# A change to a kernel

A Trainium2 kernel in raw Bass. Each change is traced through the code before it is run; then its result is given, and at the end why.

## The inputs

From the reference program:

~~~python
kernel_name = 'mk_conv_preact_d4_conv_nchw128_c5f77c'
~~~

The reference program's inputs, by name, type and shape:

~~~text
x: float32 [8, 128, 56, 56]
L0_conv_W_qkv: float32 [128, 384]
L0_conv_b_qkv: float32 [384]
L0_conv_lepe_w: float32 [128, 1, 3, 3]
L0_conv_lepe_b: float32 [128]
L0_conv_W_o: float32 [128, 128]
L0_conv_b_o: float32 [128]
L1_conv_gamma: float32 [128]
L1_conv_beta: float32 [128]
L1_conv_w_in: float32 [256, 128]
L1_conv_b_in: float32 [256]
L1_conv_w_ih: float32 [512, 256]
L1_conv_b_ih: float32 [512]
L1_conv_w_hh: float32 [512, 512]
L1_conv_b_hh: float32 [512]
L1_conv_w_out: float32 [128, 512]
L1_conv_b_out: float32 [128]
L2_conv_w3: float32 [128, 128, 3, 3]
L2_conv_w1: float32 [128, 128]
L2_conv_b: float32 [128, 128]
L3_conv_w1: float32 [128, 128, 3, 3]
L3_conv_w2: float32 [128, 128, 3, 3]
L3_conv_gamma1: float32 [128]
L3_conv_beta1: float32 [128]
L3_conv_mean1: float32 [128]
L3_conv_var1: float32 [128]
L3_conv_gamma2: float32 [128]
L3_conv_beta2: float32 [128]
L3_conv_mean2: float32 [128]
L3_conv_var2: float32 [128]
~~~

## The kernel

This version passes the check below. Parts that the changes do not touch are left out, as marked.

~~~python
import concourse.bass as bass
from concourse import mybir
from contextlib import ExitStack
F32 = mybir.dt.float32
F32R = mybir.dt.float32r
U32 = mybir.dt.uint32
ACT = mybir.ActivationFunctionType
ALU = mybir.AluOpType
AXX = mybir.AxisListType.X
B, C, H, W = 8, 128, 56, 56
HW = H * W
ROWS = 8
BLK = ROWS * W
NBLK = H // ROWS
GROUP = 4
GN_EPS = 1e-5
NWIN = 7
WIN = H // NWIN
P2 = NWIN * NWIN
W2 = WIN * WIN
HEADS = 8
HD = C // HEADS
TOPK = 4
# ... lines 24 to 29 stand in the diff
L = HW // SEG
WARM = 56
COLS = B * SEG
# ... lines 33 to 41 left out
def rsqrt_vector(e, r, v, tmp, done, d0):
# ... lines 43 to 45 left out
    e.tensor_tensor(tmp, v, r, ALU.mult).then_inc(done, 1)
    e.wait_ge(done, d0 + 2)
    e.tensor_tensor(tmp, tmp, r, ALU.mult).then_inc(done, 1)
    e.wait_ge(done, d0 + 3)
    e.tensor_scalar(tmp, tmp, -0.5, 1.5, ALU.mult, ALU.add).then_inc(done, 1)
# ... lines 51 to 53 left out
def rnn(nc, mk, a, X, bank, A, Bb, gn_tensor, gn_vector, gn_scalar, x1_dram, g_dram, s_gd, s_mvw, passed):
    CH = 2 * COLS
    with ExitStack() as ctx:
        sb, _, sem = mk(ctx)
# ... lines 58 to 69 left out
        pin = [sb(f"w_in_{k}", [C, RIN], F32R) for k in ("hi", "lo")]
        pih = [sb(f"w_ih_{k}", [128, NI, RH], F32R) for k in ("hi", "lo")]
        pout = [sb(f"w_out_{k}", [128, NH, C], F32R) for k in ("hi", "lo")]
        xa = sb("xa", [C, 2, COLS])
        xp = [sb(f"xa_{k}", [C, 2, 2, COLS], F32R) for k in ("hi", "lo")]
        tz = sb("tz", [128, 2, NI, CH])
        inp = sb("inp", [128, NI, CH])
        ip = [sb(f"inp_{k}", [128, 2, NI, CH], F32R) for k in ("hi", "lo")]
        h = sb("h", [128, 4, NH, COLS])
        hp = [sb(f"h_{k}", [128, 4, NH, COLS], F32R) for k in ("hi", "lo")]
# ... lines 80 to 107 left out
        def pre_product(pe, I, q):
# ... lines 109 to 111 left out
            for i in range(NI):
                ins = split_product(pe, bank[4 + q][:, i * CH:(i + 1) * CH], [w[:, i * 128:(i + 1) * 128] for w in pin],
                                    x, True, True)
            ins.then_inc(s_pre, 1)
        def y_product(pe, Y, q):
            pe.wait_ge(s_yd, Y + 1)
            pe.wait_ge(s_sp, Y * 2 + 6)
            for k in range(NH):
                ins = split_product(pe, bank[6 + q][:, 0:CH], [w[:, k, :] for w in pout],
                                    [v[:, 2 * q:2 * q + 2, k, :] for v in hp], k == 0, k == NH - 1)
            ins.then_inc(s_y, 1)
        def gates(pe, P, I, q, save):
            pe.wait_ge(s_inp, I + 3)
            for m in range(NH):
                pe.wait_ge(s_h, P * 8 + m + 1)
                for i in range(NI):
                    ins = split_product(pe, bank[m][:, 0:CH], [w[:, i, m * 128:(m + 1) * 128] for w in pih],
# ... lines 129 to 131 left out
        def step(pe, P, q, tt, prev, saved=None, restored=None, started=None):
            for m in range(NH):
# ... lines 134 to 137 left out
                for k in range(NH):
# ... lines 139 to 142 left out
                    ins = pe.matmul(bank[m][:, tt * COLS:(tt + 1) * COLS], w_hh[:, k, m * 128:(m + 1) * 128],
# ... lines 144 to 146 left out
        def tensor_pair(pe, P, I, q, y=None, more=True, save=False, seeded=None):
# ... lines 148 to 178 left out
        def scalar_pair(act, P, I, q, Y=None, more=True, kept=False):
# ... lines 180 to 222 left out
        def vector_pair(dve, P, I, q, tok, y=None, more=2):
# ... lines 224 to 540 left out
BORDERS = 4
def zero_border(e, pad, done):
    for edge in (0, H + 1):
        e.memset(pad[:, :, edge, :].bitcast(F32), 0.0).then_inc(done, 1)
    for edge in (0, W + 1):
        e.memset(pad[:, :, 1:1 + H, edge:edge + 1].bitcast(F32), 0.0).then_inc(done, 1)
RB = 14
NRB = H // RB
TW = W // 2
PART = RB * W
PROD = RB * TW
# ... lines 552 to 556 left out
def split_points(dve, raw, tmp, u_hi, u_lo, done, d0):
    w = raw.rearrange("p (y x) c -> p y x c", y=3)
    even, both = tmp[:, 0:384].rearrange("p (y c) -> p y c", y=3), tmp[:, 384:1152].rearrange("p (y e c) -> p y e c", y=3, e=2)
    hi, lo = (u[:].rearrange("p (y s) c -> p y s c", y=3) for u in (u_hi, u_lo))
# ... lines 561 to 573 left out
def masked_conv(nc, mk, a, X, bank, A, Bb, gn_tensor, gn_vector, gn_scalar, s_gd, s_bst, s_mvw, image_stats, passed):
    NQ = NRB * B
    with ExitStack() as ctx:
        sb, _, sem = mk(ctx)
        w3 = sb("w3", [C, 9, C])
        w1 = sb("w1", [C, C])
        on, off = sb("on_grid", [C, C]), sb("off_grid", [C, C])
# ... lines 581 to 597 left out
        with nc.Block() as block:
# ... lines 599 to 604 left out
            def _(pool):
                def lo(q):
# ... lines 607 to 625 left out
            def _(act):
# ... lines 627 to 634 left out
                def hi(q):
# ... lines 636 to 662 left out
            def _(dve):
# ... lines 664 to 702 left out
                def part_stats(q):
                    n, b = divmod(q, NRB)
                    dve.wait_ge(s_x, q + 1)
                    for h in range(2):
                        ins = dve.bn_stats(stats[:, 2 * b + h, :], X[:, q * PART + h * PROD:q * PART + (h + 1) * PROD])
# ... lines 708 to 726 left out
            def _(pe):
                gn_tensor(pe, 1)
                pe.wait_ge(s_u, SPLIT_STEPS)
                for q in range(NQ):
# ... lines 731 to 734 left out
                    for j in ORDER:
                        for dy in range(3):
                            k = dy * 4 + SLOT[j]
                            at = slice(dy * TW, dy * TW + PROD)
                            ins = split_product(pe, bank[4 * (q % 2) + j][:, 0:PROD], (u_hi[:, k, :], u_lo[:, k, :]),
                                                (v[:, q % 3, 0, SLOT[j], at], v[:, q % 3, 1, SLOT[j], at]), dy == 0, dy == 2)
                        ins.then_inc(s_m, 1)
def conv_pair(nc, mk, a, X, bank, A, Bb, gn_tensor, gn_vector, gn_scalar, xblk, passed, s_gd, out):
    NQ = 2 * NRB * B
    with ExitStack() as ctx:
        sb, _, sem = mk(ctx)
# ... lines 746 to 750 left out
        u = [[sb(f"u{i}_{k}", [C, 12, C], F32R) for k in ("hi", "lo")] for i in (1, 2)]
# ... lines 752 to 776 left out
        with nc.Block() as block:
# ... lines 778 to 790 left out
            def _(pool):
# ... lines 792 to 796 left out
                def lo(q):
# ... lines 798 to 809 left out
            def _(act):
# ... lines 811 to 820 left out
                def hi(q):
# ... lines 822 to 931 left out
            def _(pe):
                gn_tensor(pe, 2)
                pe.wait_ge(s_u, SPLIT_STEPS)
                for q in range(NQ):
# ... lines 936 to 942 left out
                    for j in ORDER:
                        for dy in range(3):
                            k = dy * 4 + SLOT[j]
                            at = slice(dy * TW, dy * TW + PROD)
                            ins = split_product(pe, bank[4 * (q % 2) + j][:, 0:PROD], (u[i][0][:, k, :], u[i][1][:, k, :]),
                                                (v[:, q % 3, 0, SLOT[j], at], v[:, q % 3, 1, SLOT[j], at]), dy == 0, dy == 2)
                        ins.then_inc(s_m, 1)
def program(nc, a, out, last_stage=4):
    root = ExitStack()
    with root:
        def mk(ctx):
            def sb(n, s, d=F32):
                return ctx.enter_context(nc.sbuf_tensor(n, s, d))
            def ps(n, s, d=F32):
                return ctx.enter_context(nc.psum_tensor(n, s, d))
            def sem(n):
                return ctx.enter_context(nc.semaphore(n))
            return sb, ps, sem
        sb, psm, sem = mk(root)
# ... lines 962 to 967 stand in the diff
        s_w4 = sem("group_matrix_loaded")
        X = sb("X", [C, B * HW + L])
        bank = [psm(f"bank{i}", [128, 512]) for i in range(8)]
# ... lines 971 to 983 left out
        def passed(e):
            e.sem_inc(s_passed, 1)
# ... lines 986 to 1011 left out
        def image_stats(e, n, done, stats=bn):
# ... lines 1013 to 1016 left out
            e.tensor_copy(mv[:, bass.ds(n, 1), :], mv1[:].unsqueeze(1)).then_inc(s_mvw, 1)
        def xblk(n, b):
            return X[:, bass.ds(n * HW + b * BLK, BLK)]
        with ExitStack() as c0:
# ... lines 1021 to 1026 left out
            im, iv, ir, it = (inorm[:, i:i + 1] for i in range(2, 6))
            s_w = sem("weights_loaded")
            s_padz = sem("pads_zero")
# ... lines 1030 to 1036 stand in the diff
            s_lg = sem("logits_product")
            s_tk = sem("topk_steps")
            s_row = sem("routes_ready")
            s_kg, s_vg = sem("keys_gathered"), [sem(f"values_gathered{i}") for i in range(3)]
            s_S = sem("scores_product")
            s_mx, s_ex, s_rd = sem("score_max"), sem("exp_done"), sem("sum_reciprocal")
            s_nP, s_nF = sem("probs_normalised"), sem("first_probs_normalised")
# ... lines 1044 to 1056 stand in the diff
            eoq, bq = sb("eo_scaled", [C, 2]), sb("bq_even_odd", [C, 2])
            b64 = sb("bias_sums", [C, 2])
            xsum = sb("window_sum", [C, P2])
            ident = sb("ident", [C, C])
# ... lines 1061 to 1067 stand in the diff
            lg = sb("lg", [P2, P2])
            m8 = sb("m8", [P2, 8])
            ix = sb("ix", [P2, 8], U32)
# ... lines 1071 to 1074 left out
            PT = sb("PT", [C, 2, PAIRS * 2 * C])
            xb = PT[:, 0, 0:2 * BLK].rearrange("p (s k) -> p s k", s=2)
            nmx = sb("nmx", [C, 2, PAIRS])
# ... lines 1078 to 1098 stand in the diff
                    skip_runtime_bounds_check_because="positions among P2 values")[1]
            def input_stats(dve, m, b):
                dve.bn_stats(bni[:, b, :], xblk(m, b)).then_inc(s_ib, 1)
            def input_aggregate(dve, m):
                dve.wait_ge(s_ib, m * NBLK + NBLK)
                passed(dve)
# ... lines 1105 to 1108 left out
            def input_mean(dve, m):
# ... lines 1110 to 1113 left out
                dve.tensor_tensor(it, mi[:, 0:1], im, ALU.subtract).then_inc(s_id, 1)
                dve.wait_ge(s_id, d0 + 2)
                dve.scalar_tensor_tensor(iv, it, it, mi[:, 1:2], ALU.mult, ALU.add).then_inc(s_id, 1)
# ... lines 1117 to 1125 left out
            def input_scale(dve, m):
                d0 = m * IN_DVE
                dve.wait_ge(s_ir, m + 1)
                rsqrt_vector(dve, ir, iv, it, s_id, d0 + 4)
                dve.scalar_tensor_tensor(it, im, -1.0, ir, ALU.mult, ALU.mult).then_inc(s_id, 1)
# ... lines 1131 to 1136 stand in the diff
                e.dma_start(vg[64 * (r % 2):64 * (r % 2) + 64, slot, r // 2, :],
                            v_dram[bass.ds(source, 1)].rearrange("u k c -> (u k) c")).then_inc(s_vg[slot], 16)
            with nc.Block() as block:
                @block.sync
                def _(sp):
# ... lines 1142 to 1147 stand in the diff
                                     (vec[:, 5:6], a["b_q"])):
# ... lines 1149 to 1162 stand in the diff
                        passed(sp)
                        sp.wait_ge(s_Tc, (n * P2) * 2 + 1)
                        passed(sp)
                        sp.dma_start(row[0:1, :], ix[:, 0:TOPK]).then_inc(s_row, 16)
                        sp.wait_ge(s_vst[0], n * (STORED * 4) + STORED * 4 + 16)
                        passed(sp)
                        sp.wait_ge(s_vst[1], n * (STORED * 3) + STORED * 3 + 16)
# ... lines 1170 to 1175 stand in the diff
                            idx = routes(sp, w)
                            sp.wait_ge(s_O, n * P2 + w + 1)
# ... lines 1178 to 1187 stand in the diff
                                     X[:, bass.ds(n * HW, HW)]).then_inc(s_bak, 16)
# ... lines 1189 to 1205 stand in the diff
                        pool.wait_ge(s_k, n * NBLK + NBLK)
                        passed(pool)
                        def window(w, par):
                            pool.wait_ge(s_S, (n * P2 + w) * PAIRS)
                            passed(pool)
                            for r, i in enumerate(routes(pool, w)):
                                ins = pool.tensor_copy(kg[:, par, r * W2:(r + 1) * W2], kT[:, bass.ds(i * W2, W2)])
                            ins.then_inc(s_kg, 1)
                        def norm_first(w, par):
                            for i, pairs in enumerate((slice(0, 2), slice(2, 3))):
# ... lines 1216 to 1232 left out
                    pool.wait_ge(s_S, (B * P2 + 1) * PAIRS)
                @block.scalar
                def _(act):
                    def evac_act(act, n, b):
                        par = b % 2
                        act.wait_ge(s_pq, n * NBLK + b + 1)
                        act.wait_ge(s_S, n * P2 * PAIRS + PAIRS)
                        for i in range(2):
                            ins = act.activation(qT[:, b * NWIN:(b + 1) * NWIN, i * W2:(i + 1) * W2],
                                                 bank[4 * par][:, 0:BLK].rearrange("p (w k) -> p w k", k=W2), ACT.Identity,
                                                 bias=bq[:, i:i + 1], scale=eoq[:, i:i + 1])
                        ins.then_inc(s_q, 1)
                        act.wait_ge(s_pV, n * NBLK + b + 3)
                        act.wait_ge(s_vst[par], n * (STORED * (4 - par)) + STORED * (b // 2) + 16)
                        act.activation(vst[:, par, 0:3, :], bank[4 * par + 3][:, 0:384].rearrange("p (i c) -> p i c", c=C),
# ... lines 1248 to 1254 stand in the diff
                        act.wait_ge(s_O, n * P2 + 3)
                        for b in range(NBLK):
# ... lines 1257 to 1259 left out
                            xw = xblk(n, b).rearrange("p (r w c) -> p w r c", r=ROWS, c=WIN)
                            act.activation(xb[:, b % 2, :].rearrange("p (w r c) -> p w r c", r=ROWS, c=WIN), xw,
                                           ACT.Identity, bias=Bb[:, bass.ds(n, 1)], scale=A[:, bass.ds(n, 1)])\
                                .then_inc(s_xb, 1)
# ... lines 1264 to 1266 left out
                        def exps(w, par):
                            if not isinstance(w, int):
                                act.wait_ge(s_T, n * P2 + w)
                            for j in range(PAIRS):
                                act.wait_ge(s_mx, (n * P2 + w) * PAIRS + j + 2)
                                act.activation(Pr[:, par, j, :], bank[j][:, 0:KEYS], ACT.Exp,
                                               bias=nmx[:, par, j:j + 1], accum_out=den[:, par, j:j + 1])\
                                    .then_inc(s_ex, 1)
                        def turned(w, par):
                            act.wait_ge(s_T, n * P2 + w + 2)
                            act.wait_ge(s_O, n * P2 + w + 2)
                            for i in range(2):
                                act.activation(PT[:, par, i * 512:(i + 1) * 512], bank[4 + i][:], ACT.Copy)\
                                    .then_inc(s_Tc, 1)
# ... lines 1281 to 1286 stand in the diff
                        passed(act)
                        act.wait_ge(s_row, n * 16 + 32)
                        passed(act)
                        fourth(0, 0)
                        act.wait_ge(s_T, n * P2 + 1)
                        exps(0, 0)
                        with act.Fori(0, (P2 - 1) // 6) as k:
# ... lines 1294 to 1301 left out
                def _(dve):
                    dve.wait_ge(s_ldx[0], 16)
                    for b in range(NBLK):
                        input_stats(dve, 0, b)
                    input_aggregate(dve, 0)
# ... lines 1307 to 1328 stand in the diff
                            dve.wait_ge(s_xb, n * NBLK + b + 2)
                            dve.tensor_reduce(xsum[:, b * NWIN:(b + 1) * NWIN], xb[:, par, :]
                                              .rearrange("p (w k) -> p w k", k=W2), AXX, ALU.add).then_inc(s_qs, 1)
                            dve.wait_ge(s_pk, n * NBLK + b + 1)
                            if b == 0:
                                dve.wait_ge(s_kg, n * P2 + 1)
# ... lines 1335 to 1346 stand in the diff
                                .then_inc(s_ws, 1)
                        dve.wait_ge(s_lg, n + 1)
                        dve.tensor_scalar(lg[:], bank[1][0:P2, 0:P2], QSCALE / (W2 * W2), None, ALU.mult).then_inc(s_tk, 1)
                        dve.wait_ge(s_tk, n * 3 + 2)
                        passed(dve)
                        dve.max(m8[:], lg[:]).then_inc(s_tk, 1)
                        dve.wait_ge(s_tk, n * 3 + 3)
                        dve.wait_ge(s_row, n * 16 + 16)
                        passed(dve)
                        dve.max_index(ix[:], m8[:], lg[:]).then_inc(s_tk, 1)
                        def maxes(w, par):
                            for j in range(PAIRS):
                                dve.wait_ge(s_S, (n * P2 + w + 1) * PAIRS + j + 1)
                                dve.tensor_reduce(nmx[:, par, j:j + 1], bank[j][:, 0:KEYS], AXX, ALU.max, negate=True)\
# ... lines 1361 to 1376 stand in the diff
                            return dve.bn_stats(bn[:, b, :], xblk(n, b))
                        def second(w):
                            dve.wait_ge(s_om, n * P2 + w + 1)
                            at = slice(w % NWIN * W2, (w % NWIN + 1) * W2)
                            dve.scalar_tensor_tensor(oT[:, w // NWIN % 2, at], bank[6][:, W2:2 * W2], eo[:, 1:2],
                                                     oh[:], ALU.mult, ALU.add).then_inc(s_o, 1)
# ... lines 1383 to 1396 stand in the diff
                                out_stats(b)
                            if more and w in STATS_AT:
# ... lines 1399 to 1403 left out
                            if more and w == MEAN_AT:
# ... lines 1405 to 1407 left out
                        for w in range(P2):
                            par = w % 2
                            maxes(w, par)
                            dve.wait_ge(s_ex, (n * P2 + w) * PAIRS + 3)
                            dve.reciprocal(rden[:, par, 0:2], den[:, par, 0:2]).then_inc(s_rd, 1)
                            between(w)
                            dve.wait_ge(s_ex, (n * P2 + w) * PAIRS + 5)
                            dve.reciprocal(rden[:, par, 2:4], den[:, par, 2:4]).then_inc(s_rd, 1)
                            dve.wait_ge(s_rd, (n * P2 + w) * 2 + 2)
                            dve.tensor_scalar(Pr[:, par, 3, :], Pr[:, par, 3, :], rden[:, par, 3:4], None, ALU.mult)\
                                .then_inc(s_nP, 1)
# ... lines 1419 to 1426 left out
                    with dve.Fori(0, B - 1) as n:
                        image(n, True)
                    image(B - 1, False)
                @block.tensor
                def _(pe):
# ... lines 1432 to 1441 stand in the diff
                                pe.wait_ge(s_ex, n * P2 * PAIRS + 1)
                            if b == 1:
                                pe.wait_ge(s_Tc, n * P2 * 2 + 1)
                                pe.wait_ge(s_o, n * P2 + 1)
                                pe.wait_ge(s_ev, n * NBLK + 1)
                            par = b % 2
                            xs = xb[:, par, :]
                            bq, bk, bv, bV = bank[4 * par:4 * par + 4]
                            pe.wait_ge(s_xb, n * NBLK + b + 2)
                            if b >= 2:
                                pe.wait_ge(s_q, n * NBLK + b - 1)
                                pe.wait_ge(s_k, n * NBLK + b - 1)
                                pe.wait_ge(s_v, n * NBLK + b - 1)
                                pe.wait_ge(s_V, n * NBLK + b)
                            pe.matmul(bq[:, 0:BLK], w_qkv[:, 0:C], xs, start=True, stop=True).then_inc(s_pq, 1)
                            pe.matmul(bk[:, 0:BLK], w_qkv[:, C:2 * C], xs, start=True, stop=True).then_inc(s_pk, 1)
# ... lines 1458 to 1460 left out
                            for i in range(4):
                                m = 128 if i < 3 else 64
                                ins = pe.matmul(bV[0:m, i * C:(i + 1) * C], xs[:, i * 128:i * 128 + m],
                                                w_qkv[:, 2 * C:3 * C], start=True, stop=True)
                            ins.then_inc(s_pV, 1)
                        pe.wait_ge(s_qs, (n + 1) * NBLK)
                        pe.wait_ge(s_q, n * NBLK + NBLK)
                        for i in range(2):
                            pe.matmul(bank[0][:, i * P2:(i + 1) * P2], w_qkv[:, i * C:(i + 1) * C], xsum[:],
# ... lines 1470 to 1496 stand in the diff
                            for j in range(PAIRS):
                                if not (isinstance(w, int) and w == 0):
                                    pe.wait_ge(s_ex, (n * P2 + w - 1) * PAIRS + j + 2)
                                pe.matmul(bank[j][:, 0:KEYS], qT[32 * j:32 * j + 32, w, :], kg[32 * j:32 * j + 32, par, :],
                                          start=True, stop=True).then_inc(s_S, 1)
                        def turn(w, par):
                            pe.wait_ge(s_nF, (n * P2 + w) * 2 + 1)
                            pe.wait_ge(s_Tc, (n * P2 + w) * 2 + 1)
                            for j in range(PAIRS):
                                if j == 2:
                                    pe.wait_ge(s_nF, (n * P2 + w) * 2 + 2)
                                if j == 3:
                                    pe.wait_ge(s_nP, n * P2 + w + 2)
                                for c in range(2):
                                    ins = pe.transpose(bank[4 + j // 2][:, (j % 2 * 2 + c) * C:(j % 2 * 2 + c + 1) * C],
                                                       Pr[:, par, j, c * C:(c + 1) * C], ident[:])
                            ins.then_inc(s_T, 1)
                        def attend(w, par, slot, third):
# ... lines 1515 to 1520 stand in the diff
                                                    vg[:, slot, c, 32 * j:32 * j + 32],
                                                    PT[:, par, (2 * j + c) * C:(2 * j + c + 1) * C],
                                                    start=(c == 0), stop=(c == 1))
                            ins.then_inc(s_O, 1)
                        scores(0, 0)
                        scores(1, 1)
                        turn(0, 0)
                        def fill(w):
# ... lines 1529 to 1540 stand in the diff
                            if more and w in (MEAN_AT, VAR_AT):
                                pe.wait_ge(s_ev, n * NBLK + b + 2)
                                if w == MEAN_AT:
# ... lines 1544 to 1572 left out
def kernel(**inputs):
# ... lines 1574 to 1576 left out
    def cols(v, n):
        return v.reshape(n, 128).T
    i = {k: np.asarray(v) for k, v in inputs.items()}
    ch = np.arange(128)
    one = np.float32(1)
    laid = {
        "x": i["x"],
# ... lines 1584 to 1590 stand in the diff
        "gamma": i["L1_conv_gamma"].reshape(128, 1),
        "beta": i["L1_conv_beta"].reshape(128, 1),
        "w_in": i["L1_conv_w_in"].T,
        "b_in": cols(i["L1_conv_b_in"], 2),
        "w_ih": i["L1_conv_w_ih"].T.reshape(2, 128, 512).transpose(1, 0, 2),
        "b_ih": cols(i["L1_conv_b_ih"], 4),
        "w_hh": i["L1_conv_w_hh"].T.reshape(4, 128, 512).transpose(1, 0, 2),
        "b_hh": cols(i["L1_conv_b_hh"], 4),
        "w_out": i["L1_conv_w_out"].T.reshape(4, 128, 128).transpose(1, 0, 2),
        "b_out": i["L1_conv_b_out"].reshape(128, 1),
        "w3": i["L2_conv_w3"].transpose(1, 2, 3, 0).reshape(128, 9, 128),
        "w1": i["L2_conv_w1"].T,
        "b2": i["L2_conv_b"],
        "c1": i["L3_conv_w1"].transpose(1, 2, 3, 0).reshape(128, 9, 128),
        "c2": i["L3_conv_w2"].transpose(1, 2, 3, 0).reshape(128, 9, 128),
        "g1": i["L3_conv_gamma1"].reshape(128, 1), "h1": i["L3_conv_beta1"].reshape(128, 1),
        "m1": i["L3_conv_mean1"].reshape(128, 1), "v1": i["L3_conv_var1"].reshape(128, 1),
# ... lines 1608 to 1613 stand in the diff
        "off_grid": ((ch[:, None] - ch[None, :]) % 4 != 0).astype(np.float32),
        "ones": np.full((128, 1), one),
    }
    nc = bacc.Bacc("TRN2", target_bir_lowering=False, num_devices=1)
    arrays, aps = {}, {}
    for k, v in laid.items():
        v = np.ascontiguousarray(v)
        arrays[f"in_{k}"] = v
        aps[k] = nc.dram_tensor(f"in_{k}", v.shape, F32, kind="ExternalInput").ap()
# ... lines 1623 to 1626 left out
~~~

## The check

Each version is built for the chip and then run in the instruction-level simulator with its race detector on. The run must end, and the outputs must be finite and agree with the reference within bounds. A version can fail by a data race, a semaphore race, a deadlock, NaN or inf, wrong values, a read of memory that it has not written, or a refusal by the build. The simulator fills memory that was never written with NaN and refuses most reads of bytes that still belong to an earlier tile. The race detector takes semaphore waits and drains, with what follows from them, as order. Queue order serves between TensorE's matmuls and transposes, except in the row-tile case below; on another engine it does not order a compute instruction's write after an earlier compute instruction's read, whatever the distance. It also counts as data races, when nothing orders them, two engines on one PSUM bank and 32-partition quadrant, reads included; two matmuls from different row tiles of one tiling mode into one bank and quadrant; and two Pool instructions in which different Q7 cores both read or both write the same 16 partitions, the cores being counted from each operand's start partition. A wait on an engine's compute instruction covers its earlier compute instructions. Most reads of SBUF or PSUM bytes last written under another tensor's name are refused, padding included.

## Change 1, to the kernel above

~~~diff
--- before.py
+++ after.py
@@ -24,6 +24,9 @@
 KEYS = TOPK * W2
 PAIRS = HEADS // 2
 QSCALE = float(C) ** -0.5
+STRIP = 32
+STRIPS = C // STRIP
+STACK = 3 * STRIP
 RIN, RH = 256, 512
 NI, NH = RIN // 128, RH // 128
 SEG = 16
@@ -962,6 +965,7 @@
         x_in = a["x"].rearrange("n c h w -> n c (h w)")
         x1_dram = nc.dram_tensor("x1_backup", [B, C, HW], F32, kind="Internal").ap()
         g_dram = nc.dram_tensor("first_gates", [PW, 128, NH * 2 * COLS], F32, kind="Internal").ap()
+        v_img = nc.dram_tensor("v_padded", [C, H + 2, W + 2], F32, kind="Internal").ap()
         v_dram = nc.dram_tensor("v_windows", [B * P2, W2, C], F32, kind="Internal").ap()
         s_root = sem("groupnorm_root")
         s_passed = sem("waits_passed")
@@ -1030,7 +1034,8 @@
             s_xb = sem("xb_ready")
             s_pq, s_pk, s_pv, s_pV = sem("q_product"), sem("k_product"), sem("v_product"), sem("vtok_product")
             s_q, s_k, s_v, s_V = sem("q_ready"), sem("k_ready"), sem("v_ready"), sem("vtok_ready")
-            s_vh = sem("v_hi_ready")
+            s_rep = [sem(f"v_rows_stacked{i}") for i in range(2)]
+            s_ve, s_vi = sem("v_edges_stored"), [sem("v_rows_stored_even"), sem("v_rows_stored_odd")]
             s_vst = [sem("v_stored_even"), sem("v_stored_odd")]
             s_qs, s_bq = sem("window_sums"), sem("query_bias_ready")
             s_wp, s_ws = sem("window_sums_product"), sem("window_sums_ready")
@@ -1044,13 +1049,14 @@
             s_T, s_Tc = sem("probs_turned"), sem("turned_copied")
             s_O, s_o, s_om = sem("attended_product"), sem("attended_ready"), sem("attended_half")
             s_out, s_ev = sem("out_product"), sem("out_added")
-            s_lp, s_la = sem("last_lepe_product"), sem("last_lepe_added")
+            s_lp, s_le = sem("lepe_product"), sem("lepe_copied")
             s_cst, s_cp = sem("consts_ready"), sem("consts_product")
             s_bak = sem("x1_saved")
             w_qkv = sb("w_qkv", [C, 3 * C])
             w_o = sb("w_o", [C, C])
-            lw = sb("lw", [C, 9])
-            w_tap = [sb(f"w_tap_{k}", [C, 9, C], F32R) for k in ("hi", "lo")]
+            lw = sb("lw", [STACK, 3 * STRIPS])
+            eye = sb("eye", [STACK, STRIP])
+            w_tap = sb("w_tap", [STACK, 3 * STRIPS, STRIP])
             vec = sb("vec", [C, 6])
             cb = sb("cb", [C, 2])
             eo = sb("eo", [C, 2])
@@ -1061,7 +1067,9 @@
             qT = sb("qT", [C, P2, 2 * W2])
             kT = sb("kT", [C, HW])
             oT = sb("oT", [C, 2, BLK])
-            vpad = [sb(f"vpad_{k}", [C, H + 2, W + 2], F32R) for k in ("hi", "lo")]
+            vpad = sb("vpad", [C, H + 2, W + 2])
+            vrow = sb("v_rows", [STACK, 2, STRIPS, ROWS, W + 2])
+            lp = sb("lepe", [C, 2, BLK])
             vst = sb("vst", [C, 2, 4, C])
             qs = sb("qs", [C, P2])
             ks = sb("ks", [C, P2])
@@ -1078,21 +1086,14 @@
             den = sb("den", [C, 2, PAIRS])
             rden = sb("rden", [C, 2, PAIRS])
             oh = sb("oh", [C, W2])
-            NW = 9
+            NW = 10
             STORED = 32
-            OUT_LAG, ADD_LAG = 2, 3
+            OUT_LAG, ADD_LAG = 3, 4
             STATS_AT = {13: 0, 15: 1, 20: 2, 22: 3, 27: 4, 29: 5, 30: 6}
-            MEAN_AT, VAR_AT = 32, 39
-            def lepe_steps():
-                at = {}
-                for b in range(NBLK - 1):
-                    last = (b + 1) * NWIN + OUT_LAG
-                    steps = range(3, last) if b == 0 else range(b * NWIN + ADD_LAG + 1, last)
-                    steps = [w for w in steps if w not in (MEAN_AT, VAR_AT)]
-                    for i, w in enumerate(steps):
-                        at[w] = (b, 27 * i // len(steps), 27 * (i + 1) // len(steps))
-                return at
-            LEPE_AT = lepe_steps()
+            MEAN_AT, VAR_AT = 33, 40
+            LEPE_AT = {NWIN * (b - 2) + 6 + dx: (b, dx) for b in range(2, NBLK) for dx in range(3)}
+            COPY_AT = {NWIN * (b - 2) + 9: b for b in range(2, NBLK)}
+            STACK_AT = {3: 2, 8: 3, 12: 4, 18: 5, 25: 6}
             def routes(e, w):
                 return nc.values_load_multi_w_load_instructions(
                     row[0:1, bass.ds(w * TOPK, TOPK)], engines=[e.engine], min_val=0, max_val=P2 - 1,
@@ -1131,6 +1132,8 @@
                 dve.tensor_copy(A[:, bass.ds(m, 1)], ir).then_inc(s_id, 1)
                 dve.wait_ge(s_id, d0 + 11)
                 dve.tensor_copy(Bb[:, bass.ds(m, 1)], it).then_inc(s_id, 1)
+            def by_row(t):
+                return t.rearrange("p (w r c) -> p r w c", r=ROWS, c=WIN)
             def following(n):
                 return nc.s_assert_within(n + 1, 1, B - 1, skip_runtime_bounds_check_because="n < B - 1 here")
             def fetch(e, source, r, slot):
@@ -1142,6 +1145,7 @@
                     sp.dma_start(group4[:], a["group4"]).then_inc(s_w4, 16)
                     sp.dma_start(X[:, 0:HW], x_in[0]).then_inc(s_ldx[0], 16)
                     for dst, src in ((w_qkv[:], a["w_qkv"]), (w_o[:], a["w_o"]), (lw[:], a["lepe_w"]),
+                                     (eye[:], a["eye"]),
                                      (vec[:, 0:3], a["b_qkv"]), (vec[:, 3:4], a["lepe_b"]), (vec[:, 4:5], a["b_o"]),
                                      (eo[:], a["even_odd"]),
                                      (ident[:], a["ident"]),
@@ -1149,14 +1153,37 @@
                         sp.dma_start(dst, src, allow_slow_non_contiguous=True).then_inc(s_w, 16)
                     for n in range(1, B):
                         sp.dma_start(X[:, n * HW:(n + 1) * HW], x_in[n]).then_inc(s_ldx[1], 16)
+                    sp.wait_ge(s_padz, BORDERS)
+                    for edge in (0, H + 1):
+                        sp.dma_start(v_img[:, edge], vpad[:, edge, :]).then_inc(s_ve, 16)
+                    sp.wait_ge(s_ve, 32)
+                    def rows_stored(n, k):
+                        sp.wait_ge(s_vi[k % 2], n * (16 * (4 - k % 2)) + 16 * ((k + 2) // 2) + 16)
+                        passed(sp)
+                    def stack(n, b, dy):
+                        sp.dma_start(vrow[STRIP * dy:STRIP * dy + STRIP, b % 2].rearrange("p i r c -> p i (r c)"),
+                                     v_img[:, b * ROWS + dy:b * ROWS + dy + ROWS]
+                                     .rearrange("(i p) r c -> p i (r c)", p=STRIP)).then_inc(s_rep[b % 2], 16)
                     with sp.Fori(0, B) as n:
                         for b in range(NBLK):
+                            if b == 0:
+                                sp.wait_ge(s_lp, n * NBLK + 1)
+                                passed(sp)
+                            sp.wait_ge(s_v, n * NBLK + b + 1)
+                            passed(sp)
+                            rows_stored(n, b - 2)
+                            rows = slice(1 + b * ROWS, 1 + (b + 1) * ROWS)
+                            sp.dma_start(v_img[:, rows], vpad[:, rows, :]).then_inc(s_vi[b % 2], 16)
                             sp.wait_ge(s_V, n * NBLK + b + 2)
                             passed(sp)
                             sp.dma_start(v_dram[bass.ds(n * P2 + b * NWIN, 6)].rearrange("(i u) k c -> (u k) i c", u=2),
                                          vst[:, b % 2, 0:3, :]).then_inc(s_vst[b % 2], 16)
                             sp.dma_start(v_dram[bass.ds(n * P2 + b * NWIN + 6, 1)].rearrange("u k c -> (u k) c"),
                                          vst[0:64, b % 2, 3, :]).then_inc(s_vst[b % 2], 16)
+                            if 2 <= b <= 3:
+                                rows_stored(n, b - 1)
+                                for dy in range(3):
+                                    stack(n, b - 2, dy)
                         sp.wait_ge(s_tk, n * 3 + 4)
                         passed(sp)
                         sp.wait_ge(s_kg, (n * P2) + 1)
@@ -1170,6 +1197,8 @@
                         passed(sp)
                         sp.wait_ge(s_row, n * 16 + 32)
                         passed(sp)
+                        rows_stored(n, NBLK - 2)
+                        rows_stored(n, NBLK - 1)
                         sp.wait_ge(s_O, n * P2 + 3)
                         passed(sp)
                         def gather(w, slot):
@@ -1178,10 +1207,15 @@
                             passed(sp)
                             for r in range(TOPK - 1):
                                 fetch(sp, idx[r] + n * P2, r, slot)
-                        with sp.Fori(0, P2 // 3) as k:
-                            for i in range(3):
-                                gather(k * 3 + i, i)
-                        gather(P2 - 1, (P2 - 1) % 3)
+                        for w in range(P2):
+                            for dy in range(3):
+                                if w - dy in STACK_AT:
+                                    b = STACK_AT[w - dy]
+                                    if dy == 0:
+                                        sp.wait_ge(s_lp, n * NBLK + b)
+                                        passed(sp)
+                                    stack(n, b, dy)
+                            gather(w, w % 3)
                         sp.wait_ge(s_ev, n * NBLK + NBLK + 1)
                         passed(sp)
                         sp.dma_start(x1_dram[bass.ds(n, 1)].rearrange("u c k -> (u c) k"),
@@ -1189,17 +1223,18 @@
                     sp.wait_ge(s_bak, 16 * B)
                 @block.gpsimd
                 def _(pool):
-                    for k in range(2):
-                        zero_border(pool, vpad[k][:].unsqueeze(1), s_padz)
-                    for sm in (s_xb, s_V, s_tk, s_kg, s_S, s_O, s_T, s_ev, s_nP, s_ex, s_o, s_Tc, s_mx):
+                    zero_border(pool, vpad[:].unsqueeze(1), s_padz)
+                    for sm in (s_lp, s_xb, s_V, s_tk, s_kg, s_S, s_O, s_T, s_ev, s_nP, s_ex, s_o, s_Tc, s_mx):
                         pool.sem_inc(sm, 1)
                     pool.sem_inc(s_O, 2)
                     pool.sem_inc(s_S, PAIRS - 1)
                     pool.sem_inc(s_pV, 2)
+                    for k in range(2):
+                        pool.sem_inc(s_vi[k], 16)
                     pool.sem_inc(s_vst[0], 16)
                     pool.sem_inc(s_vst[1], 16)
                     pool.sem_inc(s_row, 16)
-                    pool.wait_ge(s_cst, 21)
+                    pool.wait_ge(s_cst, 4)
                     with pool.Fori(0, B) as n:
                         pool.wait_ge(s_row, n * 16 + 32)
                         pool.wait_ge(s_q, n * NBLK + NBLK)
@@ -1248,7 +1283,7 @@
                                        ACT.Copy)
                         act.activation(vst[0:64, par, 3, :], bank[4 * par + 3][0:64, 384:512], ACT.Copy).then_inc(s_V, 1)
                     input_root(act, 0)
-                    act.wait_ge(s_cst, 21)
+                    act.wait_ge(s_cst, 4)
                     act.wait_ge(s_bq, 1)
                     with act.Fori(0, B) as n:
                         act.wait_ge(s_id, n * IN_DVE + IN_DVE)
@@ -1281,6 +1316,10 @@
                         def fourth(w, slot):
                             idx = routes(act, w)
                             fetch(act, idx[TOPK - 1] + n * P2, TOPK - 1, slot)
+                        act.wait_ge(s_o, n * P2 + 1)
+                        for b in range(2):
+                            act.wait_ge(s_lp, n * NBLK + b + 2)
+                            act.activation(by_row(lp[:, b, :]), bank[7 - b][:, 0:BLK], ACT.Copy).then_inc(s_le, 1)
                         act.wait_ge(s_vst[0], n * (STORED * 4) + STORED * 4 + 16)
                         passed(act)
                         act.wait_ge(s_vst[1], n * (STORED * 3) + STORED * 3 + 16)
@@ -1307,22 +1346,18 @@
                     dve.wait_ge(s_w, 16 * NW)
                     dve.tensor_scalar(eoq[:], eo[:], QSCALE, None, ALU.mult).then_inc(s_cst, 1)
                     dve.tensor_scalar(b64[:], vec[:, 0:2], float(W2), None, ALU.mult).then_inc(s_cst, 1)
-                    for k in range(9):
-                        dve.tensor_scalar(w_tap[0][:, k, :], w_o[:], lw[:, k:k + 1], None, ALU.mult).then_inc(s_cst, 1)
-                        dve.wait_ge(s_cst, 2 * k + 3)
-                        if k == 0:
-                            dve.tensor_scalar(bq[:], eoq[:], vec[:, 5:6], None, ALU.mult).then_inc(s_bq, 1)
-                        dve.scalar_tensor_tensor(w_tap[1][:, k, :], w_o[:], lw[:, k:k + 1],
-                                                 w_tap[0][:, k, :].bitcast(F32), ALU.mult, ALU.subtract)\
-                            .then_inc(s_cst, 1)
+                    dve.tensor_tensor(w_tap[:], eye[:].unsqueeze(1).to_broadcast([STACK, 3 * STRIPS, STRIP]),
+                                      lw[:].unsqueeze(2).to_broadcast([STACK, 3 * STRIPS, STRIP]), ALU.mult).then_inc(s_cst, 1)
+                    dve.wait_ge(s_cst, 1)
+                    dve.tensor_scalar(bq[:], eoq[:], vec[:, 5:6], None, ALU.mult).then_inc(s_bq, 1)
                     dve.tensor_tensor(cb[:, 0:1], vec[:, 2:3], vec[:, 3:4], ALU.add).then_inc(s_cst, 1)
                     input_mean(dve, 0)
                     input_var(dve, 0)
                     input_scale(dve, 0)
                     dve.wait_ge(s_cp, 1)
                     dve.tensor_tensor(cb[:, 1:2], bank[1][:, 0:1], vec[:, 4:5], ALU.add).then_inc(s_cst, 1)
-                    dve.wait_ge(s_cst, 22)
-                    dve.wait_ge(s_padz, 2 * BORDERS)
+                    dve.wait_ge(s_cst, 5)
+                    dve.wait_ge(s_padz, BORDERS)
                     def image(n, more):
                         for b in range(NBLK):
                             par = b % 2
@@ -1335,12 +1370,9 @@
                             dve.tensor_scalar(kT[:, b * BLK:(b + 1) * BLK], bank[4 * par + 1][:, 0:BLK], vec[:, 1:2],
                                               None, ALU.add).then_inc(s_k, 1)
                             dve.wait_ge(s_pv, n * NBLK + b + 1)
-                            vp = [v[:, 1 + b * ROWS:1 + (b + 1) * ROWS, 1:1 + W] for v in vpad]
-                            vps = bank[4 * par + 2][:, 0:BLK].rearrange("p (r c) -> p r c", c=W)
-                            dve.tensor_scalar(vp[0], vps, vec[:, 2:3], None, ALU.add).then_inc(s_vh, 1)
-                            dve.wait_ge(s_vh, n * NBLK + b + 1)
-                            dve.scalar_tensor_tensor(vp[1], vps, vec[:, 2:3], vp[0].bitcast(F32), ALU.add, ALU.subtract)\
-                                .then_inc(s_v, 1)
+                            dve.tensor_scalar(vpad[:, 1 + b * ROWS:1 + (b + 1) * ROWS, 1:1 + W],
+                                              bank[4 * par + 2][:, 0:BLK].rearrange("p (r c) -> p r c", c=W),
+                                              vec[:, 2:3], None, ALU.add).then_inc(s_v, 1)
                         for i, sums in enumerate((qs, ks)):
                             dve.wait_ge(s_wp, n * 2 + 2)
                             dve.tensor_scalar(sums[:], bank[0][:, i * P2:(i + 1) * P2], b64[:, i:i + 1], None, ALU.add)\
@@ -1361,16 +1393,12 @@
                                     .then_inc(s_mx, 1)
                         def add_out(b):
                             dve.wait_ge(s_out, n * NBLK + b + 1)
-                            args = (xblk(n, b), bank[7][:, 0:BLK])
-                            if b < NBLK - 1:
-                                ins = dve.scalar_tensor_tensor(*args, cb[:, 1:2], xblk(n, b), ALU.add, ALU.add)
-                            else:
-                                ins = dve.tensor_tensor(*args, xblk(n, b), ALU.add)
-                            ins.then_inc(s_ev, 1)
-                        def add_last_lepe():
-                            dve.wait_ge(s_lp, n + 1)
-                            dve.scalar_tensor_tensor(xblk(n, NBLK - 1), bank[7][:, 0:BLK], cb[:, 1:2], xblk(n, NBLK - 1),
-                                                     ALU.add, ALU.add).then_inc(s_la, 1)
+                            dve.scalar_tensor_tensor(xblk(n, b), bank[7][:, 0:BLK], cb[:, 1:2], xblk(n, b), ALU.add, ALU.add)\
+                                .then_inc(s_ev, 1)
+                        def copy_lepe(b):
+                            dve.wait_ge(s_lp, n * NBLK + b + 2)
+                            dve.wait_ge(s_o, n * P2 + (b - 1) * NWIN + 1)
+                            dve.tensor_copy(by_row(lp[:, b % 2, :]), bank[7][:, 0:BLK]).then_inc(s_le, 1)
                         def out_stats(b):
                             dve.wait_ge(s_ev, n * NBLK + b + 2)
                             passed(dve)
@@ -1383,14 +1411,18 @@
                         def attended(w):
                             dve.wait_ge(s_O, n * P2 + w + 4)
                             dve.wait_ge(s_o, n * P2 + w + 1)
-                            dve.tensor_scalar(oh[:], bank[6][:, 0:W2], eo[:, 0:1], None, ALU.mult).then_inc(s_om, 1)
+                            if w % NWIN == 0:
+                                dve.wait_ge(s_le, n * NBLK + w // NWIN + 1)
+                            at = slice(w % NWIN * W2, (w % NWIN + 1) * W2)
+                            dve.scalar_tensor_tensor(oh[:], bank[6][:, 0:W2], eo[:, 0:1], lp[:, w // NWIN % 2, at],
+                                                     ALU.mult, ALU.add).then_inc(s_om, 1)
                             second(w)
                         def between(w):
                             if w >= 2:
                                 attended(w - 2)
                             b, lag = divmod(w - NWIN, NWIN)
-                            if w == 0:
-                                add_last_lepe()
+                            if w in COPY_AT:
+                                copy_lepe(COPY_AT[w])
                             if b >= 0 and lag == ADD_LAG:
                                 add_out(b)
                             if b >= 0 and lag == ADD_LAG + 1:
@@ -1432,10 +1464,10 @@
                     pe.wait_ge(s_w4, 16)
                     input_mean_tensor(pe, 0)
                     input_var_tensor(pe, 0)
-                    pe.wait_ge(s_cst, 21)
+                    pe.wait_ge(s_cst, 4)
                     pe.matmul(bank[1][:, 0:1], w_o[:], cb[:, 0:1], start=True, stop=True).then_inc(s_cp, 1)
-                    pe.wait_ge(s_cst, 22)
-                    pe.wait_ge(s_padz, 2 * BORDERS)
+                    pe.wait_ge(s_cst, 5)
+                    pe.wait_ge(s_padz, BORDERS)
                     def image(n, more):
                         for b in range(NBLK):
                             if b == 0:
@@ -1470,27 +1502,30 @@
                                       start=True, stop=True).then_inc(s_wp, 1)
                         pe.wait_ge(s_V, n * NBLK + NBLK + 1)
                         pe.wait_ge(s_v, n * NBLK + NBLK)
-                        def lepe(b, i0, i1, last):
-                            for i in range(i0, i1):
-                                k, part = divmod(i, 3)
-                                dy, dx = divmod(k, 3)
-                                at = (slice(None), slice(b * ROWS + dy, b * ROWS + dy + ROWS), slice(dx, dx + W))
-                                ins = pe.matmul(bank[7][:, 0:BLK], w_tap[part // 2][:, k, :], vpad[part % 2][at],
-                                                start=(i == 0), stop=(last and i == 26))
-                            return ins
+                        def lepe(b, dx, to):
+                            if dx == 0:
+                                loads = 4 - b % 2
+                                pe.wait_ge(s_rep[b % 2], (n * loads + b // 2 + 1) * 48)
+                            for i in range(STRIPS):
+                                ins = pe.matmul(to[STRIP * i:STRIP * i + STRIP, 0:BLK], w_tap[:, dx * STRIPS + i, :],
+                                                vrow[:, b % 2, i, :, dx:dx + W], start=(dx == 0), stop=(dx == 2))
+                            if dx == 2:
+                                ins.then_inc(s_lp, 1)
                         def out(b):
                             pe.wait_ge(s_o, n * P2 + (b + 1) * NWIN + 1)
-                            alone = b == NBLK - 1
-                            if alone:
+                            if b + 2 < NBLK:
+                                pe.wait_ge(s_le, n * NBLK + b + 3)
+                            else:
                                 pe.wait_ge(s_ev, n * NBLK + b + 1)
-                            pe.matmul(bank[7][:, 0:BLK], w_o[:], oT[:, b % 2, :]
-                                      .rearrange("p (w r c) -> p r w c", r=ROWS, c=WIN), start=alone, stop=True)\
+                            pe.matmul(bank[7][:, 0:BLK], w_o[:], by_row(oT[:, b % 2, :]), start=True, stop=True)\
                                 .then_inc(s_out, 1)
-                        lepe(NBLK - 1, 0, 6, False)
+                        for dx in range(3):
+                            lepe(0, dx, bank[7])
                         pe.wait_ge(s_k, n * NBLK + NBLK)
                         pe.wait_ge(s_ws, n * 2 + 2)
                         pe.matmul(bank[1][0:P2, 0:P2], qs[:], ks[:], start=True, stop=True).then_inc(s_lg, 1)
-                        lepe(NBLK - 1, 6, 27, True).then_inc(s_lp, 1)
+                        for dx in range(3):
+                            lepe(1, dx, bank[6])
                         pe.wait_ge(s_tk, n * 3 + 2)
                         def scores(w, par):
                             pe.wait_ge(s_kg, n * P2 + w + 2)
@@ -1515,6 +1550,8 @@
                             pe.wait_ge(s_Tc, (n * P2 + w) * 2 + 3)
                             pe.wait_ge(s_vg[slot], (n * (17 if slot == 0 else 16) + third) * 64 + 64)
                             pe.wait_ge(s_o, n * P2 + w + 1)
+                            if isinstance(w, int) and w == 0:
+                                pe.wait_ge(s_le, n * NBLK + 2)
                             for j in range(PAIRS):
                                 for c in range(2):
                                     ins = pe.matmul(bank[6][32 * j:32 * j + 32, 0:C],
@@ -1529,12 +1566,12 @@
                             if more and w - 1 in (MEAN_AT, VAR_AT):
                                 pe.wait_ge(s_id, following(n) * IN_DVE + (1 if w - 1 == MEAN_AT else 4))
                             if w in LEPE_AT:
-                                b, i0, i1 = LEPE_AT[w]
-                                if i0 == 0 and b == 0:
-                                    pe.wait_ge(s_la, n + 1)
-                                elif i0 == 0:
-                                    pe.wait_ge(s_ev, n * NBLK + b + 1)
-                                lepe(b, i0, i1, False)
+                                b, dx = LEPE_AT[w]
+                                if b == 2 and dx == 0:
+                                    pe.wait_ge(s_le, n * NBLK + 2)
+                                elif dx == 0:
+                                    pe.wait_ge(s_ev, n * NBLK + b - 1)
+                                lepe(b, dx, bank[7])
                             b, lag = divmod(w - NWIN, NWIN)
                             if b >= 0 and lag == OUT_LAG:
                                 out(b)
@@ -1584,7 +1621,7 @@
         "w_qkv": i["L0_conv_W_qkv"],
         "b_qkv": cols(i["L0_conv_b_qkv"], 3),
         "b_q": i["L0_conv_b_qkv"][0:128].reshape(128, 1),
-        "lepe_w": i["L0_conv_lepe_w"].reshape(128, 9),
+        "lepe_w": i["L0_conv_lepe_w"].reshape(4, 32, 3, 3).transpose(2, 1, 3, 0).reshape(96, 12),
         "lepe_b": i["L0_conv_lepe_b"].reshape(128, 1),
         "w_o": i["L0_conv_W_o"],
         "b_o": i["L0_conv_b_o"].reshape(128, 1),
@@ -1608,6 +1645,7 @@
         "g2": i["L3_conv_gamma2"].reshape(128, 1), "h2": i["L3_conv_beta2"].reshape(128, 1),
         "m2": i["L3_conv_mean2"].reshape(128, 1), "v2": i["L3_conv_var2"].reshape(128, 1),
         "ident": np.eye(128, dtype=np.float32),
+        "eye": np.tile(np.eye(32, dtype=np.float32), (3, 1)),
         "group4": (ch[:, None] // GROUP == ch[None, :] // GROUP).astype(np.float32) / np.float32(GROUP),
         "even_odd": np.stack([ch // HD % 2 == 0, ch // HD % 2 == 1], 1).astype(np.float32),
         "on_grid": ((ch[:, None] - ch[None, :]) % 4 == 0).astype(np.float32),
~~~

### Trace

1. Hunks in order.
- STRIP=32, STRIPS=4, STACK=96. New DRAM `v_img` [128,58,58].
- `s_vh`, `s_la` go; `s_rep[2]`, `s_ve`, `s_vi[2]`, `s_le` come; `s_lp` is reused.
- `lw` [96,12], `eye` [96,32], `w_tap` [96,12,32]; single F32 `vpad`; `vrow` [96,2,4,8,58]; `lp` [128,2,448].
- NW 10, OUT_LAG 3, ADD_LAG 4, MEAN_AT 33, VAR_AT 40; LEPE_AT, COPY_AT, STACK_AT.
- `by_row`. Sync stores v, stacks rows, unrolls the gathers. Pool seeds and borders. ScalarE copies two lepes. VectorE builds taps, one `vpad` write, `copy_lepe`, and adds `lp` in `attended`. TensorE has a new `lepe`, `out` and an `attend` wait. Host layouts of `lepe_w` and `eye`.

2. Constants. Do the counts match? The load list is w_qkv, w_o, lw, eye, vec three times, eo, ident, vec 5:6: ten, so NW=10. `s_cst` runs eoq 1, b64 2, w_tap 3, cb0 4, cb1 5, which fits waits of 4, 4, 4 and 5. `bq` reads `eoq` after `wait_ge(s_cst, 1)`. The taps are used by TensorE only after `pe.wait_ge(s_cst, 5)`.

3. Tap layout. `reshape(4,32,3,3).transpose(2,1,3,0)` gives [dy, ch, dx, i], so row 32·dy+ch, column 4·dx+i. The product `eye * lw` makes a diagonal per (dx,i), indexed by `dx * STRIPS + i`. The stack puts channel i·32+p at partition 32·dy+p through `"(i p) r c -> p i (r c)"`. Block 6 with dy=2 reads padded rows 50..57, inside 58. The arithmetic is the depthwise filter; moving it ahead of `w_o` agrees with `cb`, whose `w_o` product still carries b_v + lepe_b.

4. Space. Removed: 9216 for the taps and 13456 for one pad. Added: 14848 + 3584 + 1536 + 128 + 12 = 20108 bytes. The total shrinks.

5. `s_vi`. Seed 16 each. `rows_stored(0,-2)` needs 16, (0,0) needs 32, (0,5) needs 48+16=64, (0,6) needs 64+16=80. Even blocks give four stores an image, odd three; for n=1, k=-1 needs 48+16, all earlier odd stores. `rows_stored(n, b - 2)` before each store keeps one in flight per semaphore, so partial DMA increments cannot mix, and the pool's seed precedes the first store.

6. Are stacked rows stored first? stack(0) reads padded rows 0..9, needing blocks 0 and 1: at b=2 the waits are (n,0) then (n,1). stack(1) reads 8..17, needing blocks 0,1,2: (n,2) at b=3. Later ones follow `rows_stored(n, NBLK - 2)` and `NBLK - 1`, which cover all. Rows 0 and 57 come from the `s_ve` stores, awaited at 32; columns 0 and 57 are zeroed in `vpad` before `s_padz` reaches 4. No unwritten byte is read.

7. Write after read in DRAM and `vpad`. The next image's first `v_img` store waits `s_lp` ≥ n·7+1, all earlier lepes, hence all earlier stacks through `s_rep`. The next VectorE write to `vpad` follows an `attended`, whose `s_O` follows gathers that sync issued after both `rows_stored` waits. Ordered.

8. `vrow` slots. stack(2) at w=3 waits `s_lp` ≥ n·7+2, lepe(0) done with the seed of 1; stack(6) at w=25 waits n·7+6, lepe(4) done. `s_rep[0]` for b=6, n=0 needs 4·48=192, for n=1, b=0 needs 5·48; odd slots use 3 loads. Each total is all stacks issued so far, three DMAs of 16, so the shared semaphore is waited at its full count.

9. Could sync and TensorE lock? `gather(w)` needs s_O of n·49+w+1; with seed 3 that is attend(w-3). stack(3) at w=8..10 precedes lepe(3) at fill 13. stack(4) at w=12 needs lepe(2), issued by fill 8; stack(5) at w=18 needs lepe(3), fill 15; stack(6) at w=25 needs lepe(4), fill 22. Each producer is earlier by several windows. The full order of TensorE's main loop is left out; the margins are 3 windows or more.

10. Banks 7 and 6 at image start. lepe(0) enters bank 7 and lepe(1) bank 6 after s_V ≥ n·7+8 and s_v ≥ n·7+7, which free the odd vtok and v banks. ScalarE reads after s_lp n·7+2 and n·7+3. lepe(2) waits s_le n·7+2, and `attend(0)` the same value, so both banks have been read. ScalarE's overwrite of `lp` waits `s_o` ≥ n·49+1, all reads of the previous image.

11. Bank 7 in the loop, b=3: lepe at fills 13,14,15; copy at VectorE step 16; out(1) at fill 17 waits s_le n·7+4 (copies 0..3); add_out(1) at 18; lepe(4) at 20 waits s_ev n·7+3, adds 0 and 1 plus the seed. Tail: out(5) at 45 waits s_ev n·7+6, out(6) n·7+7. MEAN_AT 33 has b=3 lag 5, after add 32, before lepe(6) at 34, and fill 34 waits `s_id`; VAR_AT 40 follows add_out(4) at 39. The reading lines there are partly left out, but no printed use overlaps.

12. `s_le` has two incrementing engines. Can a wait be met by the wrong one? VectorE's first copy needs lepe(2), which needs n·7+2 from ScalarE; ScalarE's next pair needs the last `s_o` of the image, later on VectorE than copy(6). The order is fixed.

13. `lp` on VectorE. copy(3) at step 16 waits s_o n·49+15, fourteen windows attended, while `attended(14)` has run just before. attended(21) waits s_le n·7+4. The same-engine read is covered by semaphore, not queue order.

14. Legality. `lepe` matmuls have K=96 at partition 0, M=32 at quadrants 0,32,64,96, N=448. By the Trainium skill's page on PSUM, `first_mm` clears one bank in the quadrants written, so four strips accumulate independently in one bank. All share row position 0, so no row-tile clash arises. `attended` has one PSUM tensor input. `by_row(lp)` has three free dims against a flat 448-element PSUM operand: equal counts, in order r, w, c, matching the product's rows. Could a builder demand equal ranks? Other elementwise lines have equal ranks on both sides; the Trainium skill does not say, and the printed lines do not show such a check.

15. Weighing. No race, wrong count or lock follows from the printed lines. The riskiest new access is bank 7 alternating between lepe and out; `pe.wait_ge(s_le, n * NBLK + b + 3)` with the `s_ev` waits closes it. The rank mismatch in step 14 is what remains open. The forecast is that the version will pass.

Verdict before the run: it passes the check (chance of passing: 80 in 100).

### Result

The version passed the check. It also gave the right result on a Trainium2 chip.

## Why change 1 passed

A near version failed with a semaphore race:

~~~text
SemaphoreRace: SP (I-153) waits for semaphore $128 v_rows_stored >= 64, which can be met by SP (I-108) (incremented it to 64) and also by SP (I-129) (incremented it to 80): on hardware the wait may pass after either.
~~~

From that version to this one:

~~~diff
--- before.py
+++ after.py
@@ -1036,5 +1036,5 @@
             s_q, s_k, s_v, s_V = sem("q_ready"), sem("k_ready"), sem("v_ready"), sem("vtok_ready")
             s_rep = [sem(f"v_rows_stacked{i}") for i in range(2)]
-            s_vi = sem("v_rows_stored")
+            s_ve, s_vi = sem("v_edges_stored"), [sem("v_rows_stored_even"), sem("v_rows_stored_odd")]
             s_vst = [sem("v_stored_even"), sem("v_stored_odd")]
             s_qs, s_bq = sem("window_sums"), sem("query_bias_ready")
@@ -1156,5 +1156,9 @@
                     sp.wait_ge(s_padz, BORDERS)
                     for edge in (0, H + 1):
-                        sp.dma_start(v_img[:, edge], vpad[:, edge, :]).then_inc(s_vi, 16)
+                        sp.dma_start(v_img[:, edge], vpad[:, edge, :]).then_inc(s_ve, 16)
+                    sp.wait_ge(s_ve, 32)
+                    def rows_stored(n, k):
+                        sp.wait_ge(s_vi[k % 2], n * (16 * (4 - k % 2)) + 16 * ((k + 2) // 2) + 16)
+                        passed(sp)
                     def stack(n, b, dy):
                         sp.dma_start(vrow[STRIP * dy:STRIP * dy + STRIP, b % 2].rearrange("p i r c -> p i (r c)"),
@@ -1168,6 +1172,7 @@
                             sp.wait_ge(s_v, n * NBLK + b + 1)
                             passed(sp)
+                            rows_stored(n, b - 2)
                             rows = slice(1 + b * ROWS, 1 + (b + 1) * ROWS)
-                            sp.dma_start(v_img[:, rows], vpad[:, rows, :]).then_inc(s_vi, 16)
+                            sp.dma_start(v_img[:, rows], vpad[:, rows, :]).then_inc(s_vi[b % 2], 16)
                             sp.wait_ge(s_V, n * NBLK + b + 2)
                             passed(sp)
@@ -1177,6 +1182,5 @@
                                          vst[0:64, b % 2, 3, :]).then_inc(s_vst[b % 2], 16)
                             if 2 <= b <= 3:
-                                sp.wait_ge(s_vi, n * (16 * NBLK) + 16 * (b + 2))
-                                passed(sp)
+                                rows_stored(n, b - 1)
                                 for dy in range(3):
                                     stack(n, b - 2, dy)
@@ -1194,4 +1198,6 @@
                         sp.wait_ge(s_row, n * 16 + 32)
                         passed(sp)
+                        rows_stored(n, NBLK - 2)
+                        rows_stored(n, NBLK - 1)
                         sp.wait_ge(s_O, n * P2 + 3)
                         passed(sp)
@@ -1208,6 +1214,4 @@
                                     if dy == 0:
                                         sp.wait_ge(s_lp, n * NBLK + b)
-                                        passed(sp)
-                                        sp.wait_ge(s_vi, n * (16 * NBLK) + 16 * (min(b + 2, NBLK) + 2))
                                         passed(sp)
                                     stack(n, b, dy)
@@ -1226,4 +1230,6 @@
                     pool.sem_inc(s_S, PAIRS - 1)
                     pool.sem_inc(s_pV, 2)
+                    for k in range(2):
+                        pool.sem_inc(s_vi[k], 16)
                     pool.sem_inc(s_vst[0], 16)
                     pool.sem_inc(s_vst[1], 16)
~~~

The easiest place to break was the path of v through DRAM: sync stores rows of `v_img`, then `stack` reads them back for `lepe`. All the stores and reads are DMAs, so only the completion semaphores order a read after the stores it needs.

In the near version two edge stores and every row store shared `s_vi`. At n=0, b=2 it had issued two edge stores (32), then blocks 0 (48), 1 (64) and 2 (80), before waiting for 16·(2+2)=64. That matches the message, whose I-108 and I-129 are likely the stores of blocks 1 and 2. Block 2's increment could help meet a count meant for the earlier stores.

The passing version counts edges on `s_ve`, awaited at 32, and splits rows by parity. `rows_stored(n, b - 2)` stands before each store, so no earlier store on the same semaphore is outstanding. At n=0, b=2, `rows_stored(n, b - 1)` waits for s_vi[1] ≥ 32: the pool's 16 plus block 1 alone. `rows_stored(n, NBLK - 2)` and `rows_stored(n, NBLK - 1)` cover the later stacks.

The rule is in the message and in the Trainium skill's DMA page: with two DMAs in flight on one semaphore, partial increments of the later can fill the earlier's count. The near version on a chip: not run.

The trace in hindsight. Step 5 decided it: "keeps one in flight per semaphore" is the very property the near version lacked, and its values 16, 32, 64 and 80 recount correctly. Step 6 places the waits rightly before the stacks.

Step 9 is false in "the margins are 3 windows or more": stack(2) runs at w=3, 4, 5 and lepe(2) begins at fill 6, a margin of 1, and the step never lists it. The printed waits still show no lock: stack(2) itself waits only for lepe(0), issued before the loop, and the gathers ahead of its last part, up to gather(4), wait on `s_O` only up to attend(1), though the main-loop order is left out. Steps 9 and 11 rest partly on left-out lines.

The result settles step 14's doubt about the `by_row(lp)` shapes: the build took them.

To carry over. When DMA stores on one semaphore feed later DMA reads, list the stores already issued at each wait and check that any beyond the awaited count is ordered after the increments that the wait counts.
